# A change to a kernel

A Trainium2 kernel in raw Bass. Each change is traced through the code before it is run; then its result is given, and at the end why.

## The inputs

From the reference program:

~~~python
kernel_name = 'mk_gnn_ffn_d1_gnn_r8_ab3d14'
~~~

The reference program's inputs, by name, type and shape:

~~~text
x: float32 [12500, 256]
src: int32 [212500]
dst: int32 [212500]
L0_gnn_W: float32 [256, 256]
L0_gnn_att_src: float32 [4, 64]
L0_gnn_att_dst: float32 [4, 64]
L0_gnn_bias: float32 [256]
L0_gnn_ln_gamma: float32 [256]
L0_gnn_ln_beta: float32 [256]
L0_ffn_Wr: float32 [256, 8]
L0_ffn_br: float32 [8]
L0_ffn_W1: float32 [8, 256, 512]
L0_ffn_b1: float32 [8, 512]
L0_ffn_W2: float32 [8, 512, 256]
L0_ffn_b2: float32 [8, 256]
L0_ffn_gamma: float32 [256]
L0_ffn_beta: float32 [256]
~~~

## The kernel

This version passes the check below. Parts that the changes do not touch are left out, as marked.

~~~python
from contextlib import ExitStack
import math
import concourse.bass as bass
from concourse import mybir
F32 = mybir.dt.float32
BF16 = mybir.dt.bfloat16
I32 = mybir.dt.int32
U32 = mybir.dt.uint32
ALU = mybir.AluOpType
ACT = mybir.ActivationFunctionType
X = mybir.AxisListType.X
P = 128
TILES = 14
# ... lines 14 to 19 stand in the diff
BIG = 1e30
CAPACITY_FACTOR = 1.25
# ... lines 22 to 29 stand in the diff
    return chunks, steps, blocks, groups
class At:
    def __init__(self, k, mul, off):
        self.k, self.mul, self.off = k, mul, off
    def number(self, lead=0):
        return self.k * self.mul + (self.off + lead)
    def slot(self, lead=0):
        return (self.off + lead) % self.mul
    def landed(self, dmas, lead=0):
        return self.k * (16 * dmas) + 16 * dmas * ((self.off + lead) // self.mul + 1)
class Ticks:
    def __init__(self, sem, names, back):
        self.sem, self.names, self.back, self.at = sem, names.split(), back, 0
        assert len(set(self.names)) == len(self.names)
    def mark(self, name, ins):
        assert self.names[self.at % len(self.names)] == name, (name, self.names[self.at % len(self.names)])
        self.at += 1
        ins.then_inc(self.sem, 1)
    def value(self, name, at, lead=0):
        n = len(self.names)
        return at.k * (n * at.mul) + ((at.off + lead + self.back) * n + self.names.index(name) + 1)
    def wait(self, eng, name, at, lead=0):
        eng.wait_ge(self.sem, self.value(name, at, lead))
    def skip(self, eng, names, at):
        i = self.names.index(names[0])
        assert self.names[i:i + len(names)] == list(names) and self.at % len(self.names) == i
        eng.wait_ge(self.sem, self.value(names[0], at) - 1)
        eng.sem_inc(self.sem, len(names))
        self.at += len(names)
    def credit(self, eng, ahead=()):
        full = self.back - bool(ahead)
        self.at = self.names.index(ahead[0]) if ahead else 0
        eng.sem_inc(self.sem, len(self.names) * full + self.at)
    def rest(self, eng, ahead, then=None):
        n, a = self.names.index(then[0]) if then else len(self.names), self.at
        assert self.names[a - len(ahead):a] == list(ahead)
        if a < n:
            eng.wait_ge(self.sem, len(self.names) * (self.back - 1) + a)
            eng.sem_inc(self.sem, n - a)
        self.at = n if then else 0
def build(nc, x, src_t, dst, W, att_src, att_dst, g_bias, g_gamma, g_beta, Wr, br, W1, b1, W2, b2,
          f_gamma, f_beta, out, N, E):
    D = x.shape[1]
    H, C = att_src.shape
    NE, _, F = W1.shape
    KD, KF = D // P, F // P
    chunks, STEPS, BLOCKS, GROUPS = sizes(N, E)
    HC1 = H * (C + 1)
    ONE, AS, AD = HC1, HC1 + 1, HC1 + 1 + H
    TW = AD + H
    R5 = 1 + H
    SR = R5 * TILES
    SHIFT, HAS = HC1, HC1 + H
    AW = HAS + 1
# ... lines 84 to 89 stand in the diff
            return ctx.enter_context(nc.sbuf_tensor(name, shape, dt))
        def sem(name):
            return ctx.enter_context(nc.semaphore(name))
        bank = [ctx.enter_context(nc.psum_tensor(f"bank{i}", [P, 512], F32)) for i in range(8)]
        table = nc.dram_tensor("table", [BLOCKS * P, TW], F32, kind="Internal").ap()
        x_mid = nc.dram_tensor("x_mid", [XO_ROWS, D], F32, kind="Internal").ap()
# ... lines 96 to 99 left out
        ones = sb("ones", [P, P])
        eps = sb("eps", [P, 1])
        zeros = sb("zeros", [P, D])
        g_aff = sb("g_aff", [P, 3, D])
        f_aff = sb("f_aff", [P, 2, D])
# ... lines 105 to 108 left out
        xT = sb("xT", [P, 2, KD, P])
        st1 = sb("st1", [P, ROWS_RING, 6])
        mv1 = sb("mv1", [P, ROWS_RING, 2])
        y1 = sb("y1", [P, ROWS_RING, 2])
# ... lines 113 to 115 left out
        lows = sb("lows", [1, 3, 256])
# ... lines 117 to 120 left out
        step_tab = sb("step_tab", [P, 2, SCHED], I32)
        w_tab = sb("w_tab", [P, SCHED])
        tot_i = sb("tot_i", [1, 2], I32)
# ... lines 124 to 126 left out
        tab_w = sb("tab_w", [P, 2, TW])
        x_w = sb("x_w", [P, 2, D])
        rows = sb("rows", [P, 2, TILES, TW])
        msg = sb("msg", [P, 2, TILES, HC1])
        oh = sb("oh", [P, 2, TILES, P])
# ... lines 132 to 136 left out
        mask = sb("mask", [P, 2])
# ... lines 138 to 149 left out
        adsh = sb("adsh", [P, 2, 2 * H])
# ... lines 151 to 156 left out
        acc = sb("acc", [P, AW])
        carry = sb("carry", [1, AW])
        r_t = sb("r_t", [1, 1])
        r_m = sb("r_m", [1, 2, H])
        r_d = sb("r_d", [1, 2 * H])
        r_f = sb("r_f", [1, 2 * H])
        r_c = sb("r_c", [1, HC1])
        zs = sb("zs", [P, H])
        ws = sb("ws", [P, H])
        num = sb("num", [P, HC1])
        rden = sb("rden", [P, H])
        o = sb("o", [P, D])
        st2 = sb("st2", [P, 6])
        mv2 = sb("mv2", [P, 2])
        ln2 = sb("ln2", [P, 4])
        m_lhs = sb("m_lhs", [P, 2])
        x_o = sb("x_o", [P, 2, D + 2])
        zrow = sb("zrow", [1, D + 1])
        zcol = sb("zcol", [P, KD])
        wr_sb = sb("wr_sb", [P, KD, NE])
        rt = sb("rt", [1, 16, NE])
        top_i = sb("top_i", [1, NE], U32)
        top_ii = sb("top_ii", [1, NE], I32)
        wtop = sb("wtop", [P, 2])
        w1_sb = sb("w1_sb", [P, 2, KD, F])
        w2_sb = sb("w2_sb", [P, 2, KF, D])
        b1_sb = sb("b1_sb", [P, 2, KF])
        b2_sb = sb("b2_sb", [P, 2, D])
        b2_w = sb("b2_w", [P, D])
        fx = sb("fx", [P, 3, QB, D])
        fst = sb("fst", [P, QB, 6])
        fmv = sb("fmv", [P, QB, 2])
        ft = sb("ft", [P, QB])
# ... lines 190 to 201 stand in the diff
        s_tab = [sem(f"s_tab{i}") for i in range(ROWS_RING)]
        s_pad = sem("s_pad")
        s_sched = sem("s_sched")
        s_idx = [sem(f"s_idx{i}") for i in range(2)]
        s_dst = [sem(f"s_dst{i}") for i in range(2)]
        s_rows = [sem(f"s_rows{i}") for i in range(2)]
# ... lines 208 to 214 stand in the diff
        s_pool = sem("s_pool")
# ... lines 216 to 222 stand in the diff
        p1_pe = Ticks(sem("p1_pe"), "xT rows", 4)
        p1_dve = Ticks(sem("p1_dve"), "stats mv xT", 4)
        p1_act = Ticks(sem("p1_act"), "ln rstd rows logits", 4)
        MSGS = [f"msg{i}" for i in range((TILES - ACT_TILES) // 2)]
        dve2 = Ticks(sem("dve2"), """
            wcur* r_t newseg* r_sc node* r_mn pen* r_d1 r_d RUNMAX self_z LASTMAX self_l ohT0*
            LAST_HI SEL LAST_R LAST_MID MASK LAST_LO ohT*
            NODE_V accshift NOHAS merged0 MTILE merged1 MNODE merged2 AD MAXSELF merged3 ZN mergedshift SHIFT self_d
            HI REST MID LO num0 num1 num2 num3 EDGE_V den ZE rden LE biased0 biased1 D biased2 DMIN biased3
            st msg0 mv msg1 gam msg2 normed msg3 xmid """ + " ".join(MSGS[4:]) + " st_m mv_m", 3)
# ... lines 233 to 238 stand in the diff
        HID = [f"h{i}" for i in range(2 * KF)]
        dve3 = Ticks(sem("dve3"), " ".join(DVE3_A) + " res b2 st2 mv2 " + " ".join(ROOT2) + " gam normed out", 2)
        act3 = Ticks(sem("act3"), " ".join(HID), 2)
        pe3 = Ticks(sem("pe3"), " ".join(HID) + " half xT out", 2)
        sp3 = Ticks(sem("sp3"), "stored", 3)
# ... lines 244 to 250 left out
        psA = [bank[i][:, 0:HC1] for i in (4, 5)]
        psC, psZ = bank[6][0:1, 0:AW], bank[7][0:1, 0:D + 1]
        psF = [bank[i][:, :] for i in (0, 1)]
        psU = [bank[i][:, :] for i in (2, 3, 4, 5)]
        psY = [bank[i][:, :].rearrange("p (q d) -> p q d", d=D) for i in (6, 7)]
        N_ATT = 1 + 4 * KD
# ... lines 257 to 264 stand in the diff
        WTOP = 9
        block = ctx.enter_context(nc.Block())
        def row(v):
            return v.rearrange("(a d) -> a d", a=1)
        def head_cols(ap):
            return ap.rearrange("p (h c) -> p h c", h=H)
        def over(ap, n):
            return ap.unsqueeze(len(ap.shape)).to_broadcast([*ap.shape, n])
        def hold(eng, counted):
# ... lines 274 to 283 stand in the diff
        @block.sync
        def _(sp):
            sp.dma_start(wx[:, :, 0:D], W.rearrange("(k p) n -> p k n", p=P)).then_inc(s_w, 16)
            for i, v in enumerate((att_src, att_dst)):
                sp.dma_start(att[:, i, :], v.rearrange("(a h) c -> a (h c)", a=1).to_broadcast([P, D])).then_inc(s_w, 16)
            for b in range(3):
                sp.dma_start(x_in[:, b, :], x[b * P:(b + 1) * P, :]).then_inc(s_x[b], 16)
            for i, v in enumerate((g_bias, g_gamma, g_beta)):
                sp.dma_start(g_aff[:, i, :], row(v).to_broadcast([P, D])).then_inc(s_w, 16)
            sp.wait_ge(s_setup, 1)
            sp.dma_start(first[:, 0:chunks],
                         dst[0:chunks * CHUNK].rearrange("(a c e) -> a c e", a=1, e=CHUNK)[:, :, 0],
                         allow_slow_non_contiguous=True).then_inc(s_sched, 16)
            sp.wait_ge(s_const, 6)
            pads = [(r, min(P, XO_ROWS - r)) for r in range(N, XO_ROWS, P)]
            for i, (r, n) in enumerate(pads):
                sp.dma_start(x_mid[r:r + n, :], zeros[0:n, :]).then_inc(s_tab[i] if i < ROWS_RING else s_pad, 16)
# ... lines 301 to 332 left out
            def load_window(at, lead):
                slot = at.slot(lead)
                w = sp.value_load(step_tab[0:1, 0, bass.ds(at.number(lead), 1)], min_val=0, max_val=N)
                sp.dma_start(tab_w[:, slot, :], table[bass.ds(w, P), :]).then_inc(s_win[slot], 16)
                sp.dma_start(x_w[:, slot, :], x[bass.ds(w, P), :]).then_inc(s_win[slot], 16)
            def step(at, follows):
                sp.wait_ge(s_rows[at.slot()], at.landed(TILES))
                hold(sp, s_sp_held)
                dve2.wait(sp, "ohT*", at, -1)
                hold(sp, s_sp_held)
                load_edges(at, 2)
                if not follows:
                    load_window(at, 1)
                    sp2.skip(sp, ["stored"], at)
                    return
                dve2.wait(sp, "xmid", at)
                hold(sp, s_sp_held)
                w = sp.value_load(step_tab[0:1, 0, bass.ds(at.number(-1), 1)], min_val=0, max_val=N)
                sp.dma_start(x_mid[bass.ds(w, P), :], x_o[:, at.slot(-1), 0:D]).then_inc(s_mid, 16)
                load_window(at, 1)
# ... lines 353 to 388 stand in the diff
                    at3, at2 = At(k * 2, 3, j), At(k * 3, 2, j)
                    dve3.wait(sp, "out", at2, -1)
                    hold(sp, s_sp_held)
                    load_group(at3, 2)
                    dve3.wait(sp, "out", at2)
                    hold(sp, s_sp_held)
                    sp.dma_start(out[bass.ds(at2.number() * GROUP, GROUP), :].rearrange("(q p) d -> p q d", p=P),
                                 fo[:, at2.slot(), :, :]).then_inc(s_out, 16)
# ... lines 397 to 400 left out
            dve3.wait(sp, "out", last)
            hold(sp, s_sp_held)
            tail = [(r, min(P, N - r)) for r in range((GROUPS - 1) * GROUP, N, P)]
            for q, (r, n) in enumerate(tail):
                sp.dma_start(out[r:r + n, :], fo[0:n, last.slot(), q, :]).then_inc(s_out, 16)
# ... lines 406 to 445 left out
        def _(pe):
# ... lines 447 to 490 left out
            def step(at, follows):
# ... lines 492 to 522 left out
                if follows:
                    act2.wait(pe, "lhs", at)
                    dve2.wait(pe, "mv_m", at, -1)
# ... lines 526 to 532 left out
                for t in range(TILES):
                    mm = pe.matmul(psE[:, t * 6 * H:(t + 1) * 6 * H], ohT[:, s, t, :],
                                   adsh_p[:, :, :].rearrange("p a r -> p (a r)"), start=True, stop=True)
                pe2.mark("expand", mm)
                if follows:
                    dve2.wait(pe, "mergedshift", at)
                    act2.wait(pe, "carry", at, -1)
                    pe2.mark("carry", pe.matmul(psC, sel[:, q:q + 1], acc[:, :], start=True, stop=True))
# ... lines 541 to 561 stand in the diff
                dve3.wait(pe, "xT", at, lead - 2)
                for k in range(KD):
                    for q in range(QB):
                        mm = pe.transpose(psF[k][:, q * P:(q + 1) * P],
                                          fxn[:, at.slot(lead), q, k * P:(k + 1) * P], ident[:, :])
                pe3.mark("xT", mm)
            def group(at):
                dve3.wait(pe, "xT", at, -1)
                for f in range(2 * KF):
                    e, fk = divmod(f, KF)
# ... lines 572 to 582 stand in the diff
                        transpose_rows(at, 1)
                    for f in range(2 * KF):
                        e, fk = divmod(f, KF)
                        if q == 0:
                            act3.wait(pe, HID[f], at)
# ... lines 588 to 600 stand in the diff
            p1_act.credit(act)
            act.wait_ge(s_const, 6)
            act.wait_ge(s_pool, 6)
            with act.Fori(0, BLOCKS // ROWS_RING) as k:
                for j in range(ROWS_RING):
                    at = At(k, ROWS_RING, j)
                    p1_dve.wait(act, "mv", at)
# ... lines 608 to 612 left out
                    p1_pe.wait(act, "rows", at)
# ... lines 614 to 631 left out
            def step(at, follows):
# ... lines 633 to 673 left out
                pe2.wait(act, "carry", at)
                of_last("carry", lambda: act.activation(carry[:, :], psC, ACT.Copy))
                act2.wait(act, "we", at)
                def messages(tiles, name):
                    for t in tiles:
                        for h in range(H):
                            ins = act.activation(head_cols(msg[:, s, t, :])[:, h, :],
                                                 head_cols(rows[:, s, t, 0:HC1])[:, h, :], ACT.Copy,
                                                 scale=we[:, s, t, h:h + 1])
                    act2.mark(name, ins)
                middle = TILES - ACT_TILES // 2
                messages(range(TILES - ACT_TILES, middle), "msgs0")
                dve2.wait(act, "mv", at)
# ... lines 687 to 715 stand in the diff
            def link(ins):
                done[0] += 1
                ins.then_inc(s_setup, 1)
                dve.wait_ge(s_setup, done[0])
# ... lines 720 to 727 left out
            dve.wait_ge(s_once, 1)
# ... lines 729 to 733 left out
            with dve.Fori(0, BLOCKS // ROWS_RING) as k:
                for j in range(ROWS_RING):
                    at = At(k, ROWS_RING, j)
                    dve.wait_ge(s_x[j], at.landed(1))
# ... lines 738 to 742 left out
                    p1_pe.wait(dve, "xT", at, -1)
                    p1_pe.wait(dve, "rows", at, -2)
                    p1_dve.mark("xT", dve.tensor_copy(xT[:, j % 2, :, :], psX[j % 2]))
# ... lines 746 to 748 left out
            link(dve.tensor_scalar(gap[:, :], gap[:, :], 7, None, ALU.arith_shift_right))
            link(dve.tensor_scalar(lows[:, 0, :], gap[:, :], 1.0, None, ALU.add))
            link(dve.memset(lows[:, 1, 0:1], 0.0))
# ... lines 752 to 758 stand in the diff
            link(dve.tensor_copy(s_both[:, :, :], psS[:, :].rearrange("p (a s) -> p a s", a=2)))
            for half in range(2):
                col = s_col[:, half, :]
# ... lines 762 to 800 left out
            def step(at, follows):
                s, q = at.slot(), at.slot(-1)
                mark = dve2.mark
                def own(name, lead=0):
                    dve2.wait(dve, name, at, lead)
# ... lines 806 to 835 left out
                of_last("r_t", lambda: dve.tensor_scalar(r_t[:, :], carry[:, HAS:HAS + 1], BIG, -BIG, ALU.mult, ALU.add))
                next_newseg(at, 1)
                own("r_t")
                of_last("r_sc", lambda: dve.tensor_scalar(r_sc, carry[:, SHIFT:HAS], r_t[:, 0:1], None, ALU.add))
                next_node(at, 1)
                own("r_sc")
                of_last("r_mn", lambda: dve.tensor_tensor(r_mn, r_sc, adsh[0:1, q, H:], ALU.max))
# ... lines 843 to 845 left out
                of_last("r_d", lambda: dve.tensor_tensor(r_d[:, H:], adsh[0:1, q, H:], r_mn, ALU.subtract))
# ... lines 847 to 884 left out
                mark("AD", dve.tensor_copy(adsh[:, s, 0:H], tab_w[:, s, AD:TW]))
# ... lines 886 to 891 left out
                of_last("mergedshift", lambda: dve.tensor_copy(acc[0:1, SHIFT:HAS], r_mn))
                own("ZN")
                mark("SHIFT", dve.scalar_tensor_tensor(out=adsh[:, s, H:], in0=zn[:, :], scalar=NEG_SLOPE, in1=zn[:, :],
                                                       op0=ALU.mult, op1=ALU.max))
# ... lines 896 to 913 left out
                of_last("den", lambda: dve.tensor_scalar(rden[:, :], head_cols(num[:, :])[:, :, C], DEN_EPS, None, ALU.add))
# ... lines 915 to 926 left out
                mark("D", dve.tensor_tensor(le[:, :, :], ze[:, :, :], edge_v[:, :, H:], ALU.subtract))
# ... lines 928 to 941 left out
                of_last("gam", lambda: dve.scalar_tensor_tensor(out=o[:, :], in0=o[:, :], scalar=mv2[:, 0:1],
                                                                in1=g_aff[:, 1, :], op0=ALU.subtract, op1=ALU.mult))
# ... lines 944 to 946 left out
                of_last("normed", lambda: dve.scalar_tensor_tensor(out=o[:, :], in0=o[:, :], scalar=ln2[:, 1:2],
                                                                   in1=g_aff[:, 2, :], op0=ALU.mult, op1=ALU.add))
# ... lines 949 to 952 left out
                of_last("xmid", lambda: dve.scalar_tensor_tensor(out=x_o[:, q, 0:D], in0=o[:, :], scalar=0.0,
                                                                 in1=x_w[:, q, :], op0=ALU.max, op1=ALU.add))
# ... lines 955 to 958 left out
                act2.wait(dve, "ln2", at)
# ... lines 960 to 963 left out
            for stage, name, then in ((next_wcur, "wcur*", "newseg*"), (next_newseg, "newseg*", "node*"),
                                      (next_node, "node*", "pen*"), (next_pen, "pen*", "ohT0*"),
                                      (lambda at, lead: next_ohT(at, lead, 0), "ohT0*", "ohT*"),
                                      (lambda at, lead: next_ohT(at, lead, 1), "ohT*", None)):
# ... lines 968 to 983 stand in the diff
                link(dve.tensor_scalar(rt[:, 14, :], rt[:, src, :], rt[:, 15, 0:1], None, ALU.subtract))
                assert done[0] == N_EXP[exps[0]]
# ... lines 986 to 1003 left out
            link(dve.tensor_reduce(rt[:, 15, 1:2], rt[:, 13, 0:2], X, ALU.add))
            link(dve.reciprocal(rt[:, 15, 2:3], rt[:, 15, 1:2]))
# ... lines 1006 to 1013 stand in the diff
            link(dve.tensor_scalar(b2_w[:, :], b2_sb[:, 0, :], wtop[:, 0:1], None, ALU.mult))
# ... lines 1015 to 1091 stand in the diff
    from concourse.bass_utils import run_bass_kernel_spmd as _run
    N, E = inputs["x"].shape[0], inputs["src"].shape[0]
    chunks, _, blocks, _ = sizes(N, E)
    padded = chunks * CHUNK
    host = {k: _np.ascontiguousarray(v) for k, v in inputs.items()}
    rows = _np.zeros(((blocks + ROWS_RING - 1) * P, host["x"].shape[1]), host["x"].dtype)
# ... lines 1098 to 1117 left out
~~~

## The check

Each version is built for the chip and then run in the instruction-level simulator with its race detector on. The run must end, and the outputs must be finite and agree with the reference within bounds. A version can fail by a data race, a semaphore race, a deadlock, NaN or inf, wrong values, a read of memory that it has not written, or a refusal by the build. The simulator fills memory that was never written with NaN and refuses most reads of bytes that still belong to an earlier tile.

## Change 1, to the kernel above

~~~diff
--- before.py
+++ after.py
@@ -14,6 +14,7 @@
 CUTS = (7, 11)
 ACT_TILES = 4
 CHUNK = TILES * P
+WALK = 10
 ROWS_RING = 4
 NEG_SLOPE, LN_EPS, DEN_EPS = 0.2, 1e-5, 1e-16
 ROOT_SEED = 1597463007.0
@@ -22,8 +23,8 @@
 GROUP = 512
 def sizes(N, E):
     chunks = -(-E // CHUNK)
-    steps = chunks + N // P + 1 + 1
-    steps += 1 - steps % 2
+    steps = chunks + N // P + 1
+    steps = -(-steps // (2 * WALK)) * 2 * WALK + 1
     blocks = -(-(N + 3 * P) // P)
     blocks = -(-blocks // ROWS_RING) * ROWS_RING
     groups = -(-N // GROUP)
@@ -84,6 +85,7 @@
     SCHED = 256
     assert STEPS + 3 <= SCHED and SR <= P and D == H * C
     QB = GROUP // P
+    QL = -(-(N - (GROUPS - 1) * GROUP) // P)
     XO_ROWS = (GROUPS + 1) * GROUP
     with ExitStack() as ctx:
         def sb(name, shape, dt=F32):
@@ -190,12 +192,13 @@
         fv = sb("fv", [P, QB])
         fh = sb("fh", [P, QB])
         fq = sb("fq", [P, QB])
-        fxn = msg[:, :, :, :].rearrange("p a t c -> p (a t c)")[:, 0:2 * QB * D]\
-            .rearrange("p (a q d) -> p a q d", a=2, q=QB)
-        fxT = oh[:, :, :, :].rearrange("p a t c -> p (a t c)")[:, 0:2 * KD * GROUP]\
+        flat_msg = msg[:, :, :, :].rearrange("p a t c -> p (a t c)")
+        n_msg, n_xn = 2 * TILES * HC1, 2 * QB * D
+        assert n_msg - n_xn >= max(TILES * HC1, 2 * KF * GROUP) and TILES * TW >= 2 * KD * GROUP
+        hT = flat_msg[:, 0:2 * KF * GROUP].rearrange("p (f n) -> p f n", f=2 * KF)
+        fxn = flat_msg[:, n_msg - n_xn:].rearrange("p (a q d) -> p a q d", a=2, q=QB)
+        fxT = rows[:, 1, :, :].rearrange("p t c -> p (t c)")[:, 0:2 * KD * GROUP]\
             .rearrange("p (a k n) -> p a k n", a=2, k=KD)
-        hT = rows[:, :, :, :].rearrange("p a t c -> p (a t c)")[:, 0:2 * KF * GROUP]\
-            .rearrange("p (f n) -> p f n", f=2 * KF)
         fo = sb("fo", [P, 2, QB, D])
         s_w = sem("s_w")
         s_x = [sem(f"s_x{i}") for i in range(ROWS_RING)]
@@ -208,7 +211,10 @@
         s_win = [sem(f"s_win{i}") for i in range(2)]
         s_mid = sem("s_mid")
         s_fwr = sem("s_fwr")
-        s_fw = sem("s_fw")
+        s_last_mid = sem("s_last_mid")
+        s_fw1 = [sem(f"s_fw1_{i}") for i in range(2)]
+        s_fb1 = sem("s_fb1")
+        s_fw2 = sem("s_fw2")
         s_fx = [sem(f"s_fx{i}") for i in range(3)]
         s_out = sem("s_out")
         s_const = sem("s_const")
@@ -216,7 +222,10 @@
         s_setup = sem("s_setup")
         s_once = sem("s_once")
         s_exp = sem("s_exp")
-        s_walked = sem("s_walked")
+        s_walked_dve = sem("s_walked_dve")
+        s_walked_act = sem("s_walked_act")
+        s_walked_pe = sem("s_walked_pe")
+        s_nested = sem("s_nested")
         s_granted = sem("s_granted")
         s_dve_held = sem("s_dve_held")
         s_sp_held = sem("s_sp_held")
@@ -233,6 +242,11 @@
         act2 = Ticks(sem("act2"), "asrc oh ln2 y2 lhs rexp carried acc wself oh_b* we carry msgs0 ln1 y1 msgs", 3)
         pe2 = Ticks(sem("pe2"), "agg0 lT agg1 lastT agg nodemax router turned* expand carry", 3)
         sp2 = Ticks(sem("sp2"), "stored", 3)
+        fin = At(0, 1, 0)
+        fin_dve = Ticks(sem("fin_dve"), "r_t r_sc r_mn r_d self_z self_l shift merged mergedshift self_d num den rden "
+                        "biased st mv gam normed xmid st_m mv_m", 0)
+        fin_act = Ticks(sem("fin_act"), "ln2' y2' lhs' rexp carried acc wself ln1 y1 ln2 y2 lhs", 0)
+        fin_pe = Ticks(sem("fin_pe"), "agg", 0)
         ROOT = "v vh seed sq0 t0 r0 sq1 t1 r1 sq2 t2 rstd".split()
         DVE3_A = ["st", "mv"] + ROOT + ["xn", "xT"]
         ROOT2 = [n + "'" for n in ROOT]
@@ -257,8 +271,7 @@
         N_WX = N_ATT + KD
         N_LOWS = N_WX + 9
         N_SETUP = N_LOWS + 1 + 2 * 9
-        N_WALKED = N_SETUP + 2 + 1
-        N_MEAN = N_WALKED + 2
+        N_MEAN = N_SETUP + 2 + 2
         N_EXP = [N_MEAN + 4, N_MEAN + 13, N_MEAN + 20]
         N_TOP = N_EXP[2] + 3
         N_EXPERT = N_TOP + 5
@@ -274,10 +287,13 @@
             eng.sem_inc(counted, 1)
         def walk(eng, total, step):
             step(At(0, 2, 0), False)
-            with eng.Fori(0, (STEPS - 1) // 2) as k:
-                with eng.If(k * 2 + 1 < total):
-                    for j in (1, 2):
-                        step(At(k, 2, j), True)
+            with eng.Fori(0, (STEPS - 1) // 2, WALK) as far:
+                with eng.If(far * 2 + 1 < total):
+                    with eng.Fori(far, far + WALK) as k:
+                        with eng.If(k * 2 + 1 < total):
+                            for j in (1, 2):
+                                step(At(k, 2, j), True)
+                    hold(eng, s_nested)
         def steps_to_run(eng):
             eng.wait_ge(s_sched, 64)
             return eng.value_load(tot_i[0:1, 0:1], min_val=2, max_val=STEPS)
@@ -353,36 +369,42 @@
                 sp.wait_ge(s_mid, at.k * (16 * at.mul) + 16 * at.off)
                 hold(sp, s_sp_held)
                 sp2.skip(sp, ["stored"], at)
+            sp.dma_start(wr_sb[:, :, :], Wr.rearrange("(k p) e -> p k e", p=P)).then_inc(s_fwr, 16)
+            sp.dma_start(rt[:, 0, :], row(br)).then_inc(s_fwr, 16)
+            for i, v in enumerate((f_gamma, f_beta)):
+                sp.dma_start(f_aff[:, i, :], row(v).to_broadcast([P, D])).then_inc(s_fwr, 16)
             sp2.credit(sp)
             load_edges(At(0, 2, 0), 0)
             load_edges(At(0, 2, 0), 1)
             load_window(At(0, 2, 0), 0)
             walk(sp, total, step)
-            for slot in range(2):
-                edges, windows = (total + (3 - slot)) // 2, (total + (2 - slot)) // 2
-                for s, n in ((s_idx, edges * 16), (s_dst, edges * 32), (s_win, windows * 32)):
-                    sp.wait_ge(s[slot], n)
-                    hold(sp, s_sp_held)
-            sp.dma_start(wr_sb[:, :, :], Wr.rearrange("(k p) e -> p k e", p=P)).then_inc(s_fwr, 16)
-            sp.dma_start(rt[:, 0, :], row(br)).then_inc(s_fwr, 16)
-            for i, v in enumerate((f_gamma, f_beta)):
-                sp.dma_start(f_aff[:, i, :], row(v).to_broadcast([P, D])).then_inc(s_fwr, 16)
             def load_group(at, lead):
                 sp.dma_start(fx[:, at.slot(lead), :, :],
                              x_mid[bass.ds(at.number(lead) * GROUP, GROUP), :].rearrange("(q p) d -> p q d", p=P))\
                   .then_inc(s_fx[at.slot(lead)], 16)
             load_group(At(0, 3, 0), 0)
             load_group(At(0, 3, 0), 1)
+            fin_dve.wait(sp, "xmid", fin)
+            hold(sp, s_sp_held)
+            w = sp.value_load(step_tab[0:1, 0, bass.ds(total - 1, 1)], min_val=0, max_val=N)
+            sp.dma_start(x_mid[bass.ds(w, P), :], x_o[:, 0, 0:D]).then_inc(s_last_mid, 16)
+            for slot in range(2):
+                edges, windows = (total + (3 - slot)) // 2, (total + (2 - slot)) // 2
+                for s, n in ((s_idx, edges * 16), (s_dst, edges * 32), (s_win, windows * 32)):
+                    sp.wait_ge(s[slot], n)
+                    hold(sp, s_sp_held)
             sp.wait_ge(s_setup, N_TOP)
-            for i in range(2):
-                e = sp.value_load(top_ii[0:1, i:i + 1], min_val=0, max_val=NE - 1)
+            picked = [sp.value_load(top_ii[0:1, i:i + 1], min_val=0, max_val=NE - 1) for i in range(2)]
+            for i, e in enumerate(picked):
                 sp.dma_start(w1_sb[:, i, :, :],
-                             W1[bass.ds(e, 1), :, :].rearrange("o (k p) f -> p (o k) f", p=P)).then_inc(s_fw, 16)
+                             W1[bass.ds(e, 1), :, :].rearrange("o (k p) f -> p (o k) f", p=P)).then_inc(s_fw1[i], 16)
+                sp.dma_start(b1_sb[:, i, :], b1[bass.ds(e, 1), :].rearrange("o (k p) -> p (o k)", p=P),
+                             allow_slow_non_contiguous=True).then_inc(s_fb1, 16)
+            for i, e in enumerate(picked):
                 sp.dma_start(w2_sb[:, i, :, :],
-                             W2[bass.ds(e, 1), :, :].rearrange("o (k p) f -> p (o k) f", p=P)).then_inc(s_fw, 16)
-                sp.dma_start(b1_sb[:, i, :], b1[bass.ds(e, 1), :].rearrange("o (k p) -> p (o k)", p=P),
-                             allow_slow_non_contiguous=True).then_inc(s_fw, 16)
-                sp.dma_start(b2_sb[:, i, :], b2[bass.ds(e, 1), :].to_broadcast([P, D])).then_inc(s_fw, 16)
+                             W2[bass.ds(e, 1), :, :].rearrange("o (k p) f -> p (o k) f", p=P)).then_inc(s_fw2, 16)
+                sp.dma_start(b2_sb[:, i, :], b2[bass.ds(e, 1), :].to_broadcast([P, D])).then_inc(s_fw2, 16)
+            sp.wait_ge(s_last_mid, 16)
             sp3.credit(sp)
             with sp.Fori(0, (GROUPS - 1) // 6) as k:
                 for j in range(6):
@@ -541,21 +563,6 @@
                 else:
                     pe2.skip(pe, ["carry"], at)
             walk(pe, total, step)
-            pe.wait_ge(s_setup, N_WALKED)
-            pe.wait_ge(s_walked, 3)
-            pe.matmul(psZ, m_lhs[:, 1:2], x_o[:, 1, 0:D + 1], start=False, stop=False, skip_group_check=True)
-            pe.drain().then_inc(s_once, 1)
-            pe.wait_ge(s_setup, N_MEAN)
-            for k in range(KD):
-                mm = pe.matmul(bank[0][:, k:k + 1], zrow[0:1, k * P:(k + 1) * P], ones[0:1, 0:1], start=True, stop=True)
-            mm.then_inc(s_once, 1)
-            pe.wait_ge(s_setup, N_MEAN + 1)
-            pe.wait_ge(s_fwr, 64)
-            for k in range(KD):
-                mm = pe.matmul(bank[1][0:1, 0:NE], zcol[:, k:k + 1], wr_sb[:, k, :], start=(k == 0), stop=(k == KD - 1))
-            mm.then_inc(s_once, 1)
-            pe.wait_ge(s_setup, N_TOP)
-            pe.matmul(bank[2][:, 0:2], ones[0:1, :], rt[0:1, WTOP, 0:2], start=True, stop=True).then_inc(s_once, 1)
             pe3.credit(pe, ahead=["xT"])
             def transpose_rows(at, lead):
                 dve3.wait(pe, "xn", at, lead - 1)
@@ -572,11 +579,14 @@
                     u = psU[f % len(psU)]
                     g = f - len(psU)
                     act3.wait(pe, HID[g], at, 0 if g >= 0 else -1)
+                    if fk == 0:
+                        pe.wait_ge(s_fw1[e], 16)
                     for k in range(KD):
                         mm = pe.matmul(u, w1_sb[:, e, k, fk * P:(fk + 1) * P], fxT[:, at.slot(), k, :],
                                        start=(k == 0), stop=(k == KD - 1))
                     pe3.mark(HID[f], mm)
                 dve3.wait(pe, "res", at, -1)
+                pe.wait_ge(s_setup, N_EXPERT)
                 for q in range(QB):
                     if q == QB // 2:
                         pe3.mark("half", mm)
@@ -588,13 +598,58 @@
                         mm = pe.matmul(psY[q // 2][:, q % 2, :], hT[:, f, q * P:(q + 1) * P], w2_sb[:, e, fk, :],
                                        start=(f == 0), stop=(f == 2 * KF - 1))
                 pe3.mark("out", mm)
-            pe.wait_ge(s_setup, N_EXPERT)
+            def last_group(at):
+                n = QL * P
+                dve3.wait(pe, "xT", at, -1)
+                for f in range(2 * KF):
+                    e, fk = divmod(f, KF)
+                    g = f - len(psU)
+                    act3.wait(pe, HID[g], at, 0 if g >= 0 else -1)
+                    for k in range(KD):
+                        mm = pe.matmul(psU[f % len(psU)][:, 0:n], w1_sb[:, e, k, fk * P:(fk + 1) * P],
+                                       fxT[:, at.slot(), k, 0:n], start=(k == 0), stop=(k == KD - 1))
+                    pe3.mark(HID[f], mm)
+                pe3.skip(pe, ["half", "xT"], at)
+                dve3.wait(pe, "res", at, -1)
+                for q in range(QL):
+                    for f in range(2 * KF):
+                        e, fk = divmod(f, KF)
+                        if q == 0:
+                            act3.wait(pe, HID[f], at)
+                        mm = pe.matmul(psY[q // 2][:, q % 2, :], hT[:, f, q * P:(q + 1) * P], w2_sb[:, e, fk, :],
+                                       start=(f == 0), stop=(f == 2 * KF - 1))
+                pe3.mark("out", mm)
+            pe.drain().then_inc(s_walked_pe, 1)
+            pe.wait_ge(s_walked_act, 1)
+            pe.wait_ge(s_walked_dve, 1)
+            for t in range(TILES):
+                mm = pe.matmul(psA[0], oh[:, 0, t, :], msg[:, 0, t, :], start=(t == 0), stop=(t == TILES - 1))
+            fin_pe.mark("agg", mm)
+            fin_act.wait(pe, "lhs'", fin)
+            pe.matmul(psZ, m_lhs[:, 1:2], x_o[:, 1, 0:D + 1], start=False, stop=False, skip_group_check=True)
+            pe3.credit(pe, ahead=["xT"])
             transpose_rows(At(0, 2, 0), 0)
             pe3.rest(pe, ["xT"])
+            fin_dve.wait(pe, "mv_m", fin)
+            fin_act.wait(pe, "lhs", fin)
+            pe.matmul(psZ, m_lhs[:, 0:1], x_o[:, 0, 0:D + 1], start=False, stop=False, skip_group_check=True)
+            pe.drain().then_inc(s_once, 1)
+            pe.wait_ge(s_setup, N_MEAN)
+            for k in range(KD):
+                mm = pe.matmul(bank[3][:, k:k + 1], zrow[0:1, k * P:(k + 1) * P], ones[0:1, 0:1], start=True, stop=True)
+            mm.then_inc(s_once, 1)
+            pe.wait_ge(s_setup, N_MEAN + 1)
+            pe.wait_ge(s_fwr, 64)
+            for k in range(KD):
+                mm = pe.matmul(bank[4][0:1, 0:NE], zcol[:, k:k + 1], wr_sb[:, k, :], start=(k == 0), stop=(k == KD - 1))
+            mm.then_inc(s_once, 1)
+            pe.wait_ge(s_setup, N_TOP)
+            pe.matmul(bank[5][:, 0:2], ones[0:1, :], rt[0:1, WTOP, 0:2], start=True, stop=True).then_inc(s_once, 1)
+            pe.wait_ge(s_setup, N_TOP + 1)
             with pe.Fori(0, (GROUPS - 1) // 2) as k:
                 for j in range(2):
                     group(At(k, 2, j))
-            group(At(0, 2, GROUPS - 1))
+            last_group(At(0, 2, GROUPS - 1))
         @block.scalar
         def _(act):
             act.preload_act_table_set("natural_log_exp_and_others")
@@ -687,29 +742,52 @@
                 root(0, mv2[:, 1:2])
                 messages(range(middle, TILES), "msgs")
             walk(act, total, step)
-            act.wait_ge(s_setup, N_WALKED)
-            act.activation(ln2[:, 2:3], x_o[:, 1, D + 1:D + 2], ACT.Ln, bias=eps[:, 0:1]).then_inc(s_walked, 1)
-            act.wait_ge(s_walked, 1)
-            act.activation(ln2[:, 3:4], ln2[:, 2:3], ACT.Exp, scale=-0.5).then_inc(s_walked, 1)
-            act.wait_ge(s_walked, 2)
-            act.activation(m_lhs[:, 1:2], mask[:, 1:2], ACT.Copy, scale=ln2[:, 3:4]).then_inc(s_walked, 1)
+            act.drain().then_inc(s_walked_act, 1)
+            act.wait_ge(s_walked_dve, 1)
+            act.wait_ge(s_walked_pe, 1)
+            fin_act.mark("ln2'", act.activation(ln2[:, 2:3], x_o[:, 1, D + 1:D + 2], ACT.Ln, bias=eps[:, 0:1]))
+            fin_act.wait(act, "ln2'", fin)
+            fin_act.mark("y2'", act.activation(ln2[:, 3:4], ln2[:, 2:3], ACT.Exp, scale=-0.5))
+            fin_act.wait(act, "y2'", fin)
+            fin_act.mark("lhs'", act.activation(m_lhs[:, 1:2], mask[:, 1:2], ACT.Copy, scale=ln2[:, 3:4]))
+            fin_dve.wait(act, "r_d", fin)
+            fin_act.mark("rexp", act.activation(r_f[:, :], r_d[:, :], ACT.Exp))
+            fin_act.wait(act, "rexp", fin)
+            for h in range(H):
+                ins = act.activation(head_cols(r_c[:, :])[:, h, :], head_cols(carry[:, 0:HC1])[:, h, :],
+                                     ACT.Copy, scale=r_f[:, h:h + 1])
+            fin_act.mark("carried", ins)
+            fin_pe.wait(act, "agg", fin)
+            fin_act.mark("acc", act.activation(acc[:, 0:HC1], psA[0], ACT.Copy))
+            fin_dve.wait(act, "self_d", fin)
+            fin_act.mark("wself", act.activation(ws[:, :], zs[:, :], ACT.Exp))
+            fin_dve.wait(act, "mv", fin)
+            fin_act.mark("ln1", act.activation(ln2[:, 0:1], mv2[:, 1:2], ACT.Ln, bias=eps[:, 0:1]))
+            fin_act.wait(act, "ln1", fin)
+            fin_act.mark("y1", act.activation(ln2[:, 1:2], ln2[:, 0:1], ACT.Exp, scale=-0.5))
+            fin_dve.wait(act, "mv_m", fin)
+            fin_act.mark("ln2", act.activation(ln2[:, 2:3], x_o[:, 0, D + 1:D + 2], ACT.Ln, bias=eps[:, 0:1]))
+            fin_act.wait(act, "ln2", fin)
+            fin_act.mark("y2", act.activation(ln2[:, 3:4], ln2[:, 2:3], ACT.Exp, scale=-0.5))
+            fin_act.wait(act, "y2", fin)
+            fin_act.mark("lhs", act.activation(m_lhs[:, 0:1], mask[:, 0:1], ACT.Copy, scale=ln2[:, 3:4]))
             for n in N_EXP:
                 act.wait_ge(s_setup, n)
                 act.activation(rt[:, 13, :], rt[:, 14, :], ACT.Exp).then_inc(s_exp, 1)
             act3.credit(act)
-            def group(at):
+            def group(at, n):
                 for f in range(2 * KF):
                     e, fk = divmod(f, KF)
                     pe3.wait(act, HID[f], at)
                     if f == 0:
                         pe3.wait(act, "out", at, -1)
-                    act3.mark(HID[f], act.activation(hT[:, f, :], psU[f % len(psU)], ACT.Gelu,
+                    act3.mark(HID[f], act.activation(hT[:, f, 0:n], psU[f % len(psU)][:, 0:n], ACT.Gelu,
                                                      bias=b1_sb[:, e, fk:fk + 1]))
-            act.wait_ge(s_fw, 128)
+            act.wait_ge(s_fb1, 32)
             with act.Fori(0, (GROUPS - 1) // 2) as k:
                 for j in range(2):
-                    group(At(k, 2, j))
-            group(At(0, 2, GROUPS - 1))
+                    group(At(k, 2, j), GROUP)
+            group(At(0, 2, GROUPS - 1), QL * P)
         @block.vector
         def _(dve):
             done = [0]
@@ -752,7 +830,7 @@
             link(dve.tensor_tensor_scan(lows[:, 1, 1:256], lows[:, 0, 0:255], zeros[0:1, 0:255], 0.0, ALU.add, ALU.add))
             link(dve.scalar_tensor_tensor(out=lows[:, 2, :], in0=lows[:, 1, :], scalar=-float(P), in1=first[:, 0:256],
                                           op0=ALU.mult, op1=ALU.add))
-            link(dve.tensor_scalar(tot_i[:, 0:1], lows[:, 1, chunks:chunks + 1], 1.0, None, ALU.add))
+            link(dve.tensor_scalar(tot_i[:, 0:1], lows[:, 1, chunks:chunks + 1], 0.0, None, ALU.add))
             link(dve.tensor_scalar(tot_i[:, 0:1], tot_i[:, 0:1], 1, None, ALU.bitwise_or))
             assert done[0] == N_LOWS
             dve.wait_ge(s_once, 2)
@@ -968,16 +1046,154 @@
                 stage(start, 0)
                 dve2.rest(dve, [name], [then] if then else None)
             walk(dve, total, step)
-            link(dve.drain())
-            assert done[0] == N_WALKED
+            def normalise(at, at3, lead):
+                s = at.slot(lead)
+                dve.wait_ge(s_fx[at3.slot(lead)], at3.landed(1, lead))
+                rstd_of(at, lead - 1, ["st", "mv"] + ROOT, lambda q: fx[:, at3.slot(lead), q, :], QB)
+                for q in range(QB):
+                    ins = dve.tensor_scalar(fxn[:, s, q, :], fx[:, at3.slot(lead), q, :], fmv[:, q, 0:1],
+                                            ft[:, q:q + 1], ALU.subtract, ALU.mult)
+                dve3.mark("xn", ins)
+            def move_transposed(at, lead):
+                s = at.slot(lead)
+                pe3.wait(dve, "xT", at, lead - 1)
+                for k in range(KD):
+                    ins = dve.tensor_copy(fxT[:, s, k, :], psF[k])
+                dve3.mark("xT", ins)
+            def rstd_of(at, lead, names, rows_of, n_q):
+                def own(name):
+                    dve3.wait(dve, name, at, lead)
+                for q in range(n_q):
+                    ins = dve.bn_stats(fst[:, q, :], rows_of(q))
+                dve3.mark(names[0], ins)
+                own(names[0])
+                hold(dve, s_dve_held)
+                for q in range(n_q):
+                    ins = dve.bn_aggr(fmv[:, q, :], fst[:, q, :])
+                dve3.mark(names[1], ins)
+                own(names[1])
+                dve3.mark(names[2], dve.tensor_scalar(fv[:, :], fmv[:, :, 1], LN_EPS, None, ALU.add))
+                dve3.mark(names[3], dve.tensor_scalar(fh[:, :], fmv[:, :, 1], LN_EPS, -0.5, ALU.add, ALU.mult))
+                own(names[2])
+                dve3.mark(names[4], dve.tensor_scalar(ft[:, :].bitcast(I32), fv[:, :].bitcast(I32), -0.5,
+                                                      ROOT_SEED, ALU.mult, ALU.add))
+                own(names[4])
+                for n in range(5, 14, 3):
+                    dve3.mark(names[n], dve.tensor_tensor(fq[:, :], ft[:, :], ft[:, :], ALU.mult))
+                    own(names[n])
+                    dve3.mark(names[n + 1], dve.tensor_tensor(fq[:, :], fq[:, :], fh[:, :], ALU.mult))
+                    own(names[n + 1])
+                    dve3.mark(names[n + 2], dve.scalar_tensor_tensor(out=ft[:, :], in0=fq[:, :], scalar=1.5,
+                                                                     in1=ft[:, :], op0=ALU.add, op1=ALU.mult))
+                    own(names[n + 2])
+            def group(at, at3, n_q, more):
+                s = at.slot()
+                y = fo[:, s, 0:n_q, :]
+                def own(name):
+                    dve3.wait(dve, name, at)
+                if more:
+                    normalise(at, at3, 1)
+                    move_transposed(at, 1)
+                else:
+                    dve3.skip(dve, DVE3_A, at)
+                pe3.wait(dve, "out", at)
+                sp3.wait(dve, "stored", at, -2)
+                for i in range(0, n_q, 2):
+                    n = min(2, n_q - i)
+                    ins = dve.tensor_tensor(y[:, i:i + n, :], psY[i // 2][:, 0:n, :], fxn[:, s, i:i + n, :], ALU.add)
+                dve3.mark("res", ins)
+                own("res")
+                dve3.mark("b2", dve.tensor_tensor(y, y, b2_w[:, :].unsqueeze(1).to_broadcast([P, n_q, D]), ALU.add))
+                own("b2")
+                rstd_of(at, 0, ["st2", "mv2"] + ROOT2, lambda q: y[:, q, :], n_q)
+                for q in range(n_q):
+                    ins = dve.scalar_tensor_tensor(out=y[:, q, :], in0=y[:, q, :], scalar=fmv[:, q, 0:1],
+                                                   in1=f_aff[:, 0, :], op0=ALU.subtract, op1=ALU.mult)
+                dve3.mark("gam", ins)
+                own("gam")
+                for q in range(n_q):
+                    ins = dve.scalar_tensor_tensor(out=y[:, q, :], in0=y[:, q, :], scalar=ft[:, q:q + 1],
+                                                   in1=f_aff[:, 1, :], op0=ALU.mult, op1=ALU.add)
+                dve3.mark("normed", ins)
+                own("normed")
+                dve3.mark("out", dve.tensor_tensor(y, y, fx[:, at3.slot(), 0:n_q, :], ALU.add))
+            def own(name):
+                fin_dve.wait(dve, name, fin)
+            dve.drain().then_inc(s_walked_dve, 1)
+            dve.wait_ge(s_walked_act, 1)
+            dve.wait_ge(s_walked_pe, 1)
+            mark, r_sc, r_mn = fin_dve.mark, r_m[:, 0, :], r_m[:, 1, :]
+            mark("r_t", dve.tensor_scalar(r_t[:, :], carry[:, HAS:HAS + 1], BIG, -BIG, ALU.mult, ALU.add))
+            own("r_t")
+            mark("r_sc", dve.tensor_scalar(r_sc, carry[:, SHIFT:HAS], r_t[:, 0:1], None, ALU.add))
+            own("r_sc")
+            mark("r_mn", dve.tensor_tensor(r_mn, r_sc, adsh[0:1, 0, H:], ALU.max))
+            own("r_mn")
+            dve.tensor_tensor(r_d[:, 0:H], r_sc, r_mn, ALU.subtract)
+            mark("r_d", dve.tensor_tensor(r_d[:, H:], adsh[0:1, 0, H:], r_mn, ALU.subtract))
+            mark("self_z", dve.tensor_tensor(zs[:, :], tab_w[:, 0, AS:AD], tab_w[:, 0, AD:TW], ALU.add))
+            own("self_z")
+            mark("self_l", dve.scalar_tensor_tensor(out=zs[:, :], in0=zs[:, :], scalar=NEG_SLOPE, in1=zs[:, :],
+                                                    op0=ALU.mult, op1=ALU.max))
+            mark("shift", dve.tensor_copy(acc[:, SHIFT:HAS], adsh[:, 0, H:]))
+            dve3.credit(dve, ahead=DVE3_A)
+            normalise(At(0, 2, 0), At(0, 3, 0), 0)
+            fin_act.wait(dve, "acc", fin)
+            own("shift")
+            for h in range(H):
+                row_h = head_cols(acc[0:1, 0:HC1])[:, h, :]
+                ins = dve.scalar_tensor_tensor(out=row_h, in0=row_h, scalar=r_f[:, H + h:H + h + 1],
+                                               in1=head_cols(r_c[:, :])[:, h, :], op0=ALU.mult, op1=ALU.add)
+            mark("merged", ins)
+            mark("mergedshift", dve.tensor_copy(acc[0:1, SHIFT:HAS], r_mn))
+            own("mergedshift")
+            mark("self_d", dve.tensor_tensor(zs[:, :], zs[:, :], acc[:, SHIFT:HAS], ALU.subtract))
+            fin_act.wait(dve, "wself", fin)
+            for h in range(H):
+                ins = dve.scalar_tensor_tensor(out=head_cols(num[:, :])[:, h, :],
+                                               in0=head_cols(tab_w[:, 0, 0:HC1])[:, h, :], scalar=ws[:, h:h + 1],
+                                               in1=head_cols(acc[:, 0:HC1])[:, h, :], op0=ALU.mult, op1=ALU.add)
+            mark("num", ins)
+            own("num")
+            mark("den", dve.tensor_scalar(rden[:, :], head_cols(num[:, :])[:, :, C], DEN_EPS, None, ALU.add))
+            own("den")
+            mark("rden", dve.reciprocal(rden[:, :], rden[:, :]))
+            own("rden")
+            for h in range(H):
+                c = slice(h * C, (h + 1) * C)
+                ins = dve.scalar_tensor_tensor(out=o[:, c], in0=head_cols(num[:, :])[:, h, 0:C],
+                                               scalar=rden[:, h:h + 1], in1=g_aff[:, 0, c], op0=ALU.mult, op1=ALU.add)
+            mark("biased", ins)
+            own("biased")
+            mark("st", dve.bn_stats(st2[:, :], o[:, :]))
+            own("st")
+            hold(dve, s_dve_held)
+            mark("mv", dve.bn_aggr(mv2[:, 0:2], st2[:, :]))
+            own("mv")
+            mark("gam", dve.scalar_tensor_tensor(out=o[:, :], in0=o[:, :], scalar=mv2[:, 0:1], in1=g_aff[:, 1, :],
+                                                 op0=ALU.subtract, op1=ALU.mult))
+            own("gam")
+            fin_act.wait(dve, "y1", fin)
+            mark("normed", dve.scalar_tensor_tensor(out=o[:, :], in0=o[:, :], scalar=ln2[:, 1:2], in1=g_aff[:, 2, :],
+                                                    op0=ALU.mult, op1=ALU.add))
+            own("normed")
+            mark("xmid", dve.scalar_tensor_tensor(out=x_o[:, 0, 0:D], in0=o[:, :], scalar=0.0, in1=x_w[:, 0, :],
+                                                  op0=ALU.max, op1=ALU.add))
+            own("xmid")
+            mark("st_m", dve.bn_stats(st2[:, :], x_o[:, 0, 0:D]))
+            own("st_m")
+            hold(dve, s_dve_held)
+            mark("mv_m", dve.bn_aggr(x_o[:, 0, D:D + 2], st2[:, :]))
+            move_transposed(At(0, 2, 0), 0)
+            dve3.rest(dve, DVE3_A)
             dve.wait_ge(s_once, 3)
             link(dve.tensor_copy(zrow[:, :], psZ))
             link(dve.tensor_scalar(zrow[:, 0:D], zrow[:, 0:D], zrow[:, D:D + 1], 1.0 / N, ALU.subtract, ALU.mult))
             assert done[0] == N_MEAN
             dve.wait_ge(s_once, 4)
-            link(dve.tensor_copy(zcol[:, :], bank[0][:, 0:KD]))
+            link(dve.tensor_copy(zcol[:, :], bank[3][:, 0:KD]))
             dve.wait_ge(s_once, 5)
-            link(dve.tensor_tensor(rt[:, 1, :], bank[1][0:1, 0:NE], rt[:, 0, :], ALU.add))
+            link(dve.tensor_tensor(rt[:, 1, :], bank[4][0:1, 0:NE], rt[:, 0, :], ALU.add))
             exps = [0]
             def softmax(src, to):
                 link(dve.tensor_reduce(rt[:, 15, 0:1], rt[:, src, :], X, ALU.max))
@@ -1006,8 +1222,8 @@
             link(dve.tensor_scalar(rt[:, WTOP, 0:2], rt[:, 13, 0:2], rt[:, 15, 2:3], None, ALU.mult))
             assert done[0] == N_TOP
             dve.wait_ge(s_once, 6)
-            link(dve.tensor_copy(wtop[:, :], bank[2][:, 0:2]))
-            dve.wait_ge(s_fw, 128)
+            link(dve.tensor_copy(wtop[:, :], bank[5][:, 0:2]))
+            dve.wait_ge(s_fw2, 64)
             for i in range(2):
                 flat = w2_sb[:, i, :, :].rearrange("p k d -> p (k d)")
                 link(dve.tensor_scalar(flat, flat, wtop[:, i:i + 1], None, ALU.mult))
@@ -1015,77 +1231,10 @@
             link(dve.scalar_tensor_tensor(out=b2_w[:, :], in0=b2_sb[:, 1, :], scalar=wtop[:, 1:2], in1=b2_w[:, :],
                                           op0=ALU.mult, op1=ALU.add))
             assert done[0] == N_EXPERT
-            dve3.credit(dve, ahead=DVE3_A)
-            def normalise(at, at3, lead):
-                s = at.slot(lead)
-                dve.wait_ge(s_fx[at3.slot(lead)], at3.landed(1, lead))
-                rstd_of(at, lead - 1, ["st", "mv"] + ROOT, lambda q: fx[:, at3.slot(lead), q, :])
-                for q in range(QB):
-                    ins = dve.tensor_scalar(fxn[:, s, q, :], fx[:, at3.slot(lead), q, :], fmv[:, q, 0:1],
-                                            ft[:, q:q + 1], ALU.subtract, ALU.mult)
-                dve3.mark("xn", ins)
-                pe3.wait(dve, "xT", at, lead - 1)
-                for k in range(KD):
-                    ins = dve.tensor_copy(fxT[:, s, k, :], psF[k])
-                dve3.mark("xT", ins)
-            def rstd_of(at, lead, names, rows_of):
-                def own(name):
-                    dve3.wait(dve, name, at, lead)
-                for q in range(QB):
-                    ins = dve.bn_stats(fst[:, q, :], rows_of(q))
-                dve3.mark(names[0], ins)
-                own(names[0])
-                hold(dve, s_dve_held)
-                for q in range(QB):
-                    ins = dve.bn_aggr(fmv[:, q, :], fst[:, q, :])
-                dve3.mark(names[1], ins)
-                own(names[1])
-                dve3.mark(names[2], dve.tensor_scalar(fv[:, :], fmv[:, :, 1], LN_EPS, None, ALU.add))
-                dve3.mark(names[3], dve.tensor_scalar(fh[:, :], fmv[:, :, 1], LN_EPS, -0.5, ALU.add, ALU.mult))
-                own(names[2])
-                dve3.mark(names[4], dve.tensor_scalar(ft[:, :].bitcast(I32), fv[:, :].bitcast(I32), -0.5,
-                                                      ROOT_SEED, ALU.mult, ALU.add))
-                own(names[4])
-                for n in range(5, 14, 3):
-                    dve3.mark(names[n], dve.tensor_tensor(fq[:, :], ft[:, :], ft[:, :], ALU.mult))
-                    own(names[n])
-                    dve3.mark(names[n + 1], dve.tensor_tensor(fq[:, :], fq[:, :], fh[:, :], ALU.mult))
-                    own(names[n + 1])
-                    dve3.mark(names[n + 2], dve.scalar_tensor_tensor(out=ft[:, :], in0=fq[:, :], scalar=1.5,
-                                                                     in1=ft[:, :], op0=ALU.add, op1=ALU.mult))
-                    own(names[n + 2])
-            def group(at, at3):
-                s = at.slot()
-                y = fo[:, s, :, :]
-                def own(name):
-                    dve3.wait(dve, name, at)
-                normalise(at, at3, 1)
-                pe3.wait(dve, "out", at)
-                sp3.wait(dve, "stored", at, -2)
-                for i in range(2):
-                    ins = dve.tensor_tensor(y[:, 2 * i:2 * i + 2, :], psY[i], fxn[:, s, 2 * i:2 * i + 2, :], ALU.add)
-                dve3.mark("res", ins)
-                own("res")
-                dve3.mark("b2", dve.tensor_tensor(y, y, b2_w[:, :].unsqueeze(1).to_broadcast([P, QB, D]), ALU.add))
-                own("b2")
-                rstd_of(at, 0, ["st2", "mv2"] + ROOT2, lambda q: y[:, q, :])
-                for q in range(QB):
-                    ins = dve.scalar_tensor_tensor(out=y[:, q, :], in0=y[:, q, :], scalar=fmv[:, q, 0:1],
-                                                   in1=f_aff[:, 0, :], op0=ALU.subtract, op1=ALU.mult)
-                dve3.mark("gam", ins)
-                own("gam")
-                for q in range(QB):
-                    ins = dve.scalar_tensor_tensor(out=y[:, q, :], in0=y[:, q, :], scalar=ft[:, q:q + 1],
-                                                   in1=f_aff[:, 1, :], op0=ALU.mult, op1=ALU.add)
-                dve3.mark("normed", ins)
-                own("normed")
-                dve3.mark("out", dve.tensor_tensor(y, y, fx[:, at3.slot(), :, :], ALU.add))
-            normalise(At(0, 2, 0), At(0, 3, 0), 0)
-            dve3.rest(dve, DVE3_A)
             with dve.Fori(0, (GROUPS - 1) // 6) as k:
                 for j in range(6):
-                    group(At(k * 3, 2, j), At(k * 2, 3, j))
-            group(At(0, 2, GROUPS - 1), At(0, 3, GROUPS - 1))
+                    group(At(k * 3, 2, j), At(k * 2, 3, j), QB, True)
+            group(At(0, 2, GROUPS - 1), At(0, 3, GROUPS - 1), QL, False)
 def kernel(**inputs):
     import numpy as _np
     import concourse.bacc as _bacc
~~~

### Trace

1. Hunks in order.
- `WALK = 10`; `sizes` rounds steps up to a multiple of 20, plus 1.
- `QL`: number of row blocks in the last group.
- `hT` moves into `msg` and `fxn` to the end of `msg`; `fxT` moves to `rows[:, 1]`.
- New semaphores `s_last_mid`, `s_fw1`, `s_fb1`, `s_fw2`, `s_walked_*`, `s_nested`, and `fin_dve`, `fin_act`, `fin_pe`.
- `N_MEAN` is recounted and `walk` becomes nested.
- SP: small weights early, group loads before the last x_mid store, expert loads split over semaphores.
- PE: the block after the walk is removed; `last_group`, the final aggregation, and router matmuls in banks 3, 4, 5 are added.
- ACT: the final chain is added; `group(at, n)`.
- DVE: total drops the extra step; the final chain is added; `normalise` is split from `move_transposed`; router reads follow the banks.

2. Is every step still run by `walk`? Total is odd because of `bitwise_or` 1. Step 0 runs outside; k runs while 2k+1 < total, so step indices 1..total-1 run in pairs. The outer test at `far` is true whenever any inner one is. The last index is even, hence slot 0. `s_nested` is only incremented, never awaited in the printed lines. Whether `Fori` takes a loop variable as its bounds is builder behaviour, and nothing printed speaks against it.

3. Do the new views overlap live data? The `psY` view gives two D-wide pieces per 512-column bank, so D = 256 and KD = 2. `fxn` takes the last 2048 elements of `flat_msg`; the assertion keeps it clear of `msg[:, 0]`, which the final aggregation still reads. DVE writes `fxn` after `s_walked_act` and `s_walked_pe`, so slot 1's users have finished. `hT` covers `msg[:, 0]` but ACT writes it only after its own wait for `fin_pe` "agg". `fxT` uses 2048 elements of `rows[:, 1]`. The gathers into `rows` are in lines left out; SP's step awaits `s_rows` for the current step, and no further gather is shown.

4. SP's order. Each following step ends by waiting `s_mid`, so earlier stores have landed before `load_group(0)` and `load_group(1)`, which read x_mid rows 0..1023. The last store, to the window of step total-1, is in flight beside those two loads. The loops step by 6 groups and finish with group GROUPS-1, so GROUPS is 1 modulo 6. With 7 groups or more N exceeds 3072 and the last window lies far above row 1023. Later group loads follow `sp.wait_ge(s_last_mid, 16)`. `w` comes from `step_tab[total - 1]`, and `x_o[:, 0]` is awaited through "xmid". No overlap at that size.

5. The tick lists. With back 0 and `At(0, 1, 0)` a value is index + 1. DVE marks r_t, r_sc, r_mn, r_d, self_z, self_l, shift, merged, mergedshift, self_d, num, den, rden, biased, st, mv, gam, normed, xmid, st_m, mv_m: the list's order. ACT's ln2' to lhs marks match too. Cross waits are acyclic: "rexp" needs r_d; "acc" needs agg; "merged" needs acc; "wself" needs self_d; "num" needs wself. DVE's `normalise` stands before its wait for "acc" and needs only `s_fx[0]` at 16, issued before SP's wait for "xmid". No deadlock there.

6. PE's `pe3` counts. The hunk that removes PE's block keeps, as a context line after `walk(pe, total, step)`:
`pe3.credit(pe, ahead=["xT"])`
A later hunk adds the same line after the psZ matmul with `m_lhs[:, 1:2]`:
`+            pe3.credit(pe, ahead=["xT"])`
Neither removes the other. Does the second credit do anything? `credit` executes `eng.sem_inc(self.sem, len(names)*full + self.at)` and assigns `self.at` afresh. The Python position ends the same, so no assertion objects, but the semaphore is raised twice.

7. The numbers. Let n = 2·KF + 3 names and i = n - 2, the index of "xT". `back` is 2 and `ahead` makes `full` 1, so one credit is n + i = 2n - 2. Two give 4n - 4. For KF = 4: n = 11, i = 9, one credit 20, two 40.
DVE in `move_transposed(At(0, 2, 0), 0)` waits `pe3.wait(dve, "xT", at, lead - 1)`, value (0 - 1 + 2)·n + i + 1 = 21. With one credit, 21 is reached by the mark on the last transpose. With two, the semaphore already reads 40 before `transpose_rows` issues a transpose. 4n - 4 ≥ 2n - 1 for every n here, so KF does not matter.

8. Does another edge order the `psF` transposes before DVE's `tensor_copy(fxT[:, s, k, :], psF[k])`? PE transposes after DVE's "xn". Afterwards DVE waits `fin_act` "acc", "wself" and "y1", and its own ticks. "acc" depends on `fin_pe` "agg", issued before the transposes; "wself" and "y1" depend on DVE and ACT only. `s_once` 3, which PE raises after the transposes, is awaited by DVE only after `move_transposed`. So nothing orders PE's writes of banks 0 and 1 before DVE's reads. In time the transposes probably finish earlier, since DVE has a long chain in between, but there is no edge: the Trainium skill's overview says the engines run in parallel and synchronise only through semaphores.

9. Further along, ACT waits `pe3` HID[0] at value 2n + 1 = 23. The semaphore passed 40 long ago, so after `s_fb1` ACT may read psU bank 2 before or while PE writes it. The Trainium skill's PSUM page makes a TensorE write against a ScalarE read on one bank and quadrant a collision. `pe3.rest` waits n + i + 1 on the same inflated semaphore and passes; every `pe3` wait is loose by 20, so nothing hangs. PE's two credits, both `sem_inc`s ahead of the transposes, already meet DVE's 21 by themselves, so the fault shows on the data rather than as competing increments.

10. Other places. Expert matmuls wait `s_fw1`, output matmuls wait N_EXPERT, and bank 5 is reused after N_TOP + 1. `s_fwr` is 4·16 = 64, `s_fb1` 32, `s_fw2` 64: they match. `N_MEAN = N_SETUP + 4` loses the one drain link, as it should. Slot 1's window, then slot 0's, is added to psZ, each behind its `lhs` tick.

11. Weighing. The duplicated credit is certain on every schedule: the first loosened wait of another engine is DVE's on the transposed rows, and the unordered PE write and DVE read of `psF` is met before ACT's early read of `psU`. Wrong or stale values could follow, but the detector should report the unordered accesses first. The forecast is a data race.

Verdict before the run: it fails with a data race (chance of passing: 4 in 100).

### Result

The version failed with a data race.

~~~text
PsumBankConflict: PSUM bank conflict (core 0): DVE READ(bank0) and the earlier PE WRITE(bank0) both use PSUM bank 0, partitions 0-31, and nothing orders them: the earlier instruction is PE instruction #7581 and engine DVE is only synchronized with PE instructions through #7576.
Prior Instruction I-1589 :  PE Matmult out=[dt.float32@bank0_set+384:[[512, 128], [1, 128]]] in=[dt.float32@ident_set:[[128, 128], [1, 128]], dt.float32@msg_set+6000:[[7280, 128], [1, 128]]] start_tensor_calc=True stop_tensor_calc=True is_transpose=True tile_size=(128, 128) tile_position=(0, 0) 
Current Instruction I-3394 : DVE TensorCopy wait:S[pe3]>=21 out=[dt.float32@rows_set+3766:[[7532, 128], [1, 512]]] in=[dt.float32@bank0_set:[[512, 128], [1, 512]]] 
~~~

## Trying a fix

Steps 6 to 8 found this: DVE's `S[pe3]>=21` is met by two credits of 20, so PE #7581, the `bank0_set+384` transpose, is unordered against `DVE READ(bank0)`. A repair must leave one credit; the leftover after `walk` goes, since the change issues its own before `transpose_rows`.

~~~diff
--- before.py
+++ after.py
@@ -564,5 +564,4 @@
                     pe2.skip(pe, ["carry"], at)
             walk(pe, total, step)
-            pe3.credit(pe, ahead=["xT"])
             def transpose_rows(at, lead):
                 dve3.wait(pe, "xn", at, lead - 1)
~~~

One credit leaves `pe3` at 20, the transposes' mark makes 21 and `pe3.rest` makes 22, so DVE's copy and ACT's wait for 23 each follow the PE write they need. The remaining credit precedes the first mark, and `self.at` still starts at "xT". The risk is a later fault hidden until now, in the last group or the moved views; the printed counts there agree, so a pass is likely. Chance of passing: 90 in 100.

The patched version passed the check.

The run confirms that one credit is enough: with `pe3` at 20 before the transposes, the patched version passes the simulator's check, though it was not run on a chip. The patch cures the fault, since the wait of 21 again needs the transposes' mark. It gives up no overlap and no part of the change. The print shows no second place that credits `pe3`. The other hunks passed together, and no run tested any of them alone.

## Why change 1 failed

The Trainium skill's overview gives the rule that engines order each other only through semaphores, and its PSUM page adds that a PE write and a DVE read may not meet in one bank and quadrant. Before the change these lines were protected by the single credit: the wait on "xT" could be met only by the mark on the last transpose. A chip would be exposed too (not run), because every `pe3` wait was 20 short, so ACT's Gelu could also read bank 2 before its matmul.

The trace in hindsight. Steps 6 to 8 decided it. The message prints only the wait of 21; that is 2n - 1, so n is 11, and step 7's 20 and 40 follow from it.

One small false claim stands in step 8: `"wself" and "y1" depend on DVE and ACT only`. "wself" waits for "self_d", which follows "merged" and so "acc" and PE's "agg"; "y1" follows in turn. The conclusion stands, since "agg" precedes the transposes.

Step 10 is too broad where it says `Expert matmuls wait `s_fw1`, output matmuls wait N_EXPERT`. Only `group` has these waits. `last_group` has neither, and is covered because PE runs `group` before it, which needs GROUPS above 1.

Step 4 rests on a guess that GROUPS is at least 7 and that the last window lies high; step 3 leaves the gathers to unprinted lines; step 2 leaves the `Fori` bounds to the builder. The patched version keeps all three places, so the check accepts them.

Step 9's second fault, ACT's early read, has the same cause and is gone from the patched version.

To carry over. When a change moves a block that primes a semaphore, check that the old priming call is gone: recount the semaphore's value before the first wait, since a helper that resets its own Python count hides a double increment.
